# A change to a kernel

A Trainium2 kernel in raw Bass. Each change is traced through the code before it is run; then its result is given, and at the end why.

## The inputs

The reference program's inputs, by name, type and shape:

~~~text
dense_ctx: float32 [512, 16]
ids: int32 [512, 39]
tbl_0: float32 [1250, 16]
tbl_1: float32 [125000, 16]
tbl_2: float32 [1000, 16]
tbl_3: float32 [1000, 16]
tbl_4: float32 [1000, 16]
tbl_5: float32 [125000, 16]
tbl_6: float32 [1250, 16]
tbl_7: float32 [12500, 16]
tbl_8: float32 [125000, 16]
tbl_9: float32 [1250, 16]
tbl_10: float32 [1250, 16]
tbl_11: float32 [1000, 16]
tbl_12: float32 [1000, 16]
tbl_13: float32 [1000, 16]
tbl_14: float32 [1000, 16]
tbl_15: float32 [12500, 16]
tbl_16: float32 [1250, 16]
tbl_17: float32 [125000, 16]
tbl_18: float32 [12500, 16]
tbl_19: float32 [12500, 16]
tbl_20: float32 [12500, 16]
tbl_21: float32 [12500, 16]
tbl_22: float32 [1000, 16]
tbl_23: float32 [125000, 16]
tbl_24: float32 [125000, 16]
tbl_25: float32 [12500, 16]
tbl_26: float32 [12500, 16]
tbl_27: float32 [1000, 16]
tbl_28: float32 [1250, 16]
tbl_29: float32 [1250, 16]
tbl_30: float32 [12500, 16]
tbl_31: float32 [1250, 16]
tbl_32: float32 [1000, 16]
tbl_33: float32 [1250, 16]
tbl_34: float32 [1000, 16]
tbl_35: float32 [125000, 16]
tbl_36: float32 [1000, 16]
tbl_37: float32 [125000, 16]
tbl_38: float32 [1000, 16]
W_top1: float32 [400, 512]
b_top1: float32 [512]
W_top2: float32 [512, 256]
b_top2: float32 [256]
W_top3: float32 [256, 1]
L0_rec_f0: float32 [1521, 128]
L0_rec_f1: float32 [4992, 128]
L0_rec_f2: float32 [4992, 128]
~~~

## The kernel

This version passes the check below.

~~~python
from contextlib import ExitStack
import numpy as np
import concourse.bass as bass
from concourse import mybir
from concourse.alu_op_type import AluOpType as ALU
F32 = mybir.dt.float32
F32R = mybir.dt.float32r
I32 = mybir.dt.int32
ACT = mybir.ActivationFunctionType
AX_X = mybir.AxisListType.X
FIELDS = 39
EMB = 16
BATCH = 512
MAPS = 128
P = 128
SAMPLES = P // EMB
TILES = 4
CHUNKS = 4
GROUPS = BATCH // P
GROUP_TILES = TILES * CHUNKS
CHUNK = TILES * P
CHUNK_SAMPLES = TILES * SAMPLES
SHIFTS = (FIELDS + 1) // 2
SHIFT0 = FIELDS - SHIFTS + 1
PAIRS = SHIFTS * FIELDS
CROSS = PAIRS - FIELDS
BLOCK_SHIFTS = P // FIELDS
BLOCK = BLOCK_SHIFTS * FIELDS
PAIR_BLOCKS = -(-SHIFTS // BLOCK_SHIFTS)
def block_shifts(k):
    return range(BLOCK_SHIFTS * k, min(BLOCK_SHIFTS * (k + 1), SHIFTS))
def block_rows(k):
    return len(block_shifts(k)) * FIELDS
BANK_FIELDS = 4
BANKS = -(-FIELDS // BANK_FIELDS)
RING = 5
ACT_BANKS = (0, 2, 3, 5, 6, 8, 9)
DVE_BANKS = (1, 4, 7)
assert sorted(ACT_BANKS + DVE_BANKS) == list(range(BANKS))
def bank_fields(j):
    return range(BANK_FIELDS * j, min(BANK_FIELDS * (j + 1), FIELDS))
ACT_SLOT = {f: n for n, f in enumerate(f for j in ACT_BANKS for f in bank_fields(j))}
DVE_ORDER = [f for j in DVE_BANKS for f in bank_fields(j)]
SLOTS = len(ACT_SLOT) + 2
POS_CROSS1 = (0, 6, 11, 16, 21, 26, 31)
POS_CROSS1_LATE = (8, 12, 16, 20, 24, 28, 31)
POS_C1_HIGH = 33
POS_C1_LOW = 35
POS_TILE_T = 5
POS_ROWS = 28
POS_FIELD_T = (29, 32, 35, 38)
SUM_BANKS = (1, 3, 5, 8)
SUM_PARTS = len(SUM_BANKS)
POS_POOLED = 2
POS_CROSS3 = (176, 177, 178, 179, 180, 181)
POS_OUT2 = 180
POS_OUT3 = 182
POS_TOWER1 = (184, 185, 186, 187)
POS_RELU1 = 188
POS_TOWER2 = 190
POS_RELU2 = 191
POS_TOWER3 = 194
POS_Y = 195
FIRST = 4
GATHER_STEPS = 7
MLP1 = 512
MLP2 = 256
DENSE = 16
K_MLP1 = 3
def at(group, per_group, const):
    return group * per_group + const
def cin_program(nc, ids, tables, dense_t, w0_a, w0_b, w1, w2, wt1, bt1, wt2, bt2, wt3, out):
    with ExitStack() as ctx:
        def sb(name, shape, dt=F32):
            return ctx.enter_context(nc.sbuf_tensor(name, shape, dt))
        def sem(name):
            return ctx.enter_context(nc.semaphore(name))
        prod = ctx.enter_context(nc.psum_tensor("prod", [P, RING, 512], F32))
        aux = ctx.enter_context(nc.psum_tensor("aux", [P, 512], F32))
        mid = ctx.enter_context(nc.psum_tensor("mid", [P, 512], F32))
        pool_ps = ctx.enter_context(nc.psum_tensor("pool_ps", [P, 512], F32))
        ids_sb = sb("ids_sb", [P, FIELDS], I32)
        rows = sb("rows", [P, 2 * FIELDS, EMB])
        x_field = sb("x_field", [2 * FIELDS, P * EMB])
        x_col = sb("x_col", [P, CHUNKS, TILES, FIELDS])
        pair_one = sb("pair_one", [BLOCK, 2, CHUNK])
        pairs = sb("pairs", [BLOCK, 2, PAIR_BLOCKS, CHUNK])
        w0_sum = sb("w0_sum", [BLOCK, PAIR_BLOCKS, MAPS])
        w1_h = sb("w1_h", [P, FIELDS * MAPS], F32R)
        w1_l = sb("w1_l", [P, FIELDS * MAPS], F32R)
        w2_sb = sb("w2_sb", [P, FIELDS * MAPS])
        c1_h = sb("c1_h", [P, 2, CHUNK], F32R)
        c1_l = sb("c1_l", [P, 2, CHUNK], F32R)
        terms = sb("terms", [P, 2, SLOTS, MAPS])
        c2 = sb("c2", [P, 2, MAPS])
        x_diag = sb("x_diag", [P, TILES, SAMPLES, FIELDS + 1])
        pooled = sb("pooled", [P, FIELDS + 1, P])
        out1 = sb("out1", [P, P])
        out1_done = sb("out1_done", [P, P])
        out2 = sb("out2", [P, P])
        out3 = sb("out3", [P, P])
        dense_sb = sb("dense_sb", [DENSE, BATCH])
        wt1_sb = sb("wt1_sb", [P, K_MLP1, MLP1])
        wt1_d = sb("wt1_d", [DENSE, MLP1])
        wt2_sb = sb("wt2_sb", [P, MLP1 // P, MLP2])
        wt3_sb = sb("wt3_sb", [P, MLP2 // P])
        bt1_sb = sb("bt1_sb", [P, MLP1 // P])
        bt2_sb = sb("bt2_sb", [P, MLP2 // P])
        h1 = sb("h1", [P, MLP1 // P, P])
        h2 = sb("h2", [P, MLP2 // P, P])
        y_sb = sb("y_sb", [1, BATCH])
        ident = sb("ident", [P, P])
        own = sb("own", [P, SAMPLES])
        warm = sb("warm", [P, 1])
        w1_raw = pooled[:, :, :].rearrange("p f b -> p (f b)")[:, 0:FIELDS * MAPS]
        w0_a_raw = terms[:, 0, 0:PAIR_BLOCKS, :]
        w0_b_raw = terms[:, 0, PAIR_BLOCKS:2 * PAIR_BLOCKS, :]
        ids_loaded = sem("ids_loaded")
        w0_loaded = sem("w0_loaded")
        w1_loaded = sem("w1_loaded")
        w2_loaded = sem("w2_loaded")
        tower_loaded = sem("tower_loaded")
        rows_loaded = sem("rows_loaded")
        rows_doubled = sem("rows_doubled")
        consts_step = sem("consts_step")
        consts_ready = sem("consts_ready")
        w0_zeroed = sem("w0_zeroed")
        w0_ready = sem("w0_ready")
        w1_high = sem("w1_high")
        w1_ready = sem("w1_ready")
        field_t_ready = sem("field_t_ready")
        field_t_copied = sem("field_t_copied")
        tile_t_ready = sem("tile_t_ready")
        x_col_ready = sem("x_col_ready")
        one_loaded = [sem(f"one_loaded_{n}") for n in range(2)]
        other_loaded = [[sem(f"other_loaded_{n}_{k}") for k in range(PAIR_BLOCKS)] for n in range(2)]
        first_pairs_ready = sem("first_pairs_ready")
        pairs_ready = sem("pairs_ready")
        cross1_ready = sem("cross1_ready")
        c1_high = sem("c1_high")
        c1_low = sem("c1_low")
        out1_saved = sem("out1_saved")
        out1_ready = sem("out1_ready")
        prod_ready = sem("prod_ready")
        act_bank_done = sem("act_bank_done")
        dve_unit_done = sem("dve_unit_done")
        c2_ready = sem("c2_ready")
        x_diag_ready = sem("x_diag_ready")
        pool_ready = sem("pool_ready")
        pooled_saved = sem("pooled_saved")
        cross3_ready = sem("cross3_ready")
        out2_ready = sem("out2_ready")
        out3_ready = sem("out3_ready")
        h1_ready = sem("h1_ready")
        h1_saved = sem("h1_saved")
        h2_ready = sem("h2_ready")
        h2_saved = sem("h2_saved")
        y_ready = sem("y_ready")
        y_saved = sem("y_saved")
        y_stored = sem("y_stored")
        def act_count(group, t, n):
            return at(group, len(ACT_BANKS) * GROUP_TILES, len(ACT_BANKS) * t + n)
        def dve_count(group, t, n):
            return at(group, len(DVE_ORDER) * GROUP_TILES, len(DVE_ORDER) * t + n)
        def tile_count(group, t, per_tile=1):
            return at(group, per_tile * GROUP_TILES, per_tile * t)
        def chunk_count(group, c, per_chunk=1):
            return at(group, per_chunk * CHUNKS, per_chunk * c)
        def parity_count(group, c, per_chunk):
            return at(group, per_chunk * CHUNKS // 2, per_chunk * (c // 2 + 1))
        def is_first(group, c):
            return isinstance(group, int) and group == 0 and c == 0
        def wait_pairs(eng, group, c, k):
            if is_first(group, c):
                eng.wait_ge(first_pairs_ready, k + 1)
            else:
                eng.wait_ge(pairs_ready, chunk_count(group, c, PAIR_BLOCKS) + (k + 1 - PAIR_BLOCKS))
        def make_pairs(ns, c, k, done):
            n = block_rows(k)
            ns.tensor_tensor(pairs[0:n, c % 2, k, :], pairs[0:n, c % 2, k, :], pair_one[0:n, c % 2, :],
                             ALU.mult).then_inc(done, 1)
        def comes_late(group, c):
            return c % CHUNKS == 0 or isinstance(group, int) and group == 0 and c == 1
        def pool_products(group, c, i):
            todo = [(c + 1, k) for k in ((1,), (2, 3), (4, 5, 6), ())[i]]
            if i == 0 and comes_late(group, c + 1):
                todo = [(c + 1, 0)] + todo
            if i == TILES - 1 and not comes_late(group, c + 2):
                todo = todo + [(c + 2, 0)]
            return [(chunk, k) for chunk, k in todo if not (is_last(group) and chunk >= CHUNKS)]
        def run(step, eng, before):
            before()
            for t in range(FIRST):
                step(0, t)
            with eng.Fori(0, GROUPS - 1) as group:
                for t in range(FIRST, FIRST + GROUP_TILES):
                    step(group, t)
            for t in range(FIRST, GROUP_TILES):
                step(GROUPS - 1, t)
        def is_last(group):
            return isinstance(group, int) and group == GROUPS - 1
        def is_start(group, t):
            return isinstance(group, int) and group == 0 and t == 0
        block = ctx.enter_context(nc.Block())
        @block.sync
        def _(sp):
            sp.dma_start(ids_sb[:, :], ids[0:P, :]).then_inc(ids_loaded, 16)
            full, rest = (PAIR_BLOCKS - 1) * BLOCK, block_rows(PAIR_BLOCKS - 1)
            sp.dma_start(w0_a_raw[0:BLOCK, 0:PAIR_BLOCKS - 1, :],
                         w0_a[0:full, :].rearrange("(k p) m -> p k m", p=BLOCK)).then_inc(w0_loaded, 16)
            sp.dma_start(w0_a_raw[0:rest, PAIR_BLOCKS - 1, :], w0_a[full:PAIRS, :]).then_inc(w0_loaded, 16)
            sp.dma_start(w0_b_raw[0:BLOCK, 0:PAIR_BLOCKS - 1, :],
                         w0_b[0:full, :].rearrange("(k p) m -> p k m", p=BLOCK)).then_inc(w0_loaded, 16)
            sp.wait_ge(w0_zeroed, 1)
            sp.dma_start(w0_b_raw[0:CROSS - full, PAIR_BLOCKS - 1, :], w0_b[full:CROSS, :]).then_inc(w0_loaded, 16)
            sp.dma_start(w1_raw.rearrange("g (f m) -> g f m", m=MAPS),
                         w1.rearrange("(f g) m -> g f m", g=MAPS)).then_inc(w1_loaded, 16)
            sp.dma_start(w2_sb[:, :].rearrange("g (f m) -> g f m", m=MAPS),
                         w2.rearrange("(f g) m -> g f m", g=MAPS)).then_inc(w2_loaded, 16)
            sp.dma_start(wt1_sb[:, :, :], wt1[0:K_MLP1 * P, :].rearrange("(k p) m -> p k m", p=P)).then_inc(tower_loaded, 16)
            sp.dma_start(wt1_d[:, :], wt1[K_MLP1 * P:, :]).then_inc(tower_loaded, 16)
            sp.dma_start(wt2_sb[:, :, :], wt2.rearrange("(k p) m -> p k m", p=P)).then_inc(tower_loaded, 16)
            sp.dma_start(wt3_sb[:, :], wt3).then_inc(tower_loaded, 16)
            sp.dma_start(bt1_sb[:, :], bt1).then_inc(tower_loaded, 16)
            sp.dma_start(bt2_sb[:, :], bt2).then_inc(tower_loaded, 16)
            sp.dma_start(dense_sb[:, :], dense_t).then_inc(tower_loaded, 16)
            def spread_fields(group, c):
                cols = slice((c % CHUNKS) * CHUNK, (c % CHUNKS + 1) * CHUNK)
                if c % CHUNKS == 0:
                    sp.wait_ge(field_t_copied, at(group, len(POS_FIELD_T), (c // CHUNKS + 1) * len(POS_FIELD_T)))
                elif not (isinstance(group, int) and group == 0 and c < 2):
                    sp.wait_ge(cross1_ready, chunk_count(group, c - 1))
                for r in range(BLOCK_SHIFTS):
                    sp.dma_start(pair_one[r * FIELDS:(r + 1) * FIELDS, c % 2, :],
                                 x_field[0:FIELDS, cols]).then_inc(one_loaded[c % 2], 16)
                for k in range(PAIR_BLOCKS):
                    for r, t in enumerate(block_shifts(k)):
                        sp.dma_start(pairs[r * FIELDS:(r + 1) * FIELDS, c % 2, k, :],
                                     x_field[SHIFT0 + t:SHIFT0 + t + FIELDS, cols]).then_inc(other_loaded[c % 2][k], 16)
            spread_fields(0, 0)
            spread_fields(0, 1)
            with sp.Fori(0, GROUPS - 1) as group:
                sp.wait_ge(rows_loaded, at(group, 16 * FIELDS, 16 * FIELDS))
                sp.dma_start(ids_sb[:, :], ids[bass.ds(group * P + P, P), :]).then_inc(ids_loaded, 16)
                for c in range(2, 2 + CHUNKS):
                    spread_fields(group, c)
            for c in range(2, CHUNKS):
                spread_fields(GROUPS - 1, c)
            sp.wait_ge(y_saved, GROUPS)
            sp.dma_start(out, y_sb[:, :]).then_inc(y_stored, 16)
            sp.wait_ge(y_stored, 16)
        @block.gpsimd
        def _(pool):
            def gather(fields):
                for f in fields:
                    nc.gpsimd.indirect_dma_start(
                        rows[:, f, :], None, tables[f],
                        bass.IndirectOffsetOnAxis(ap=ids_sb[:, f:f + 1], axis=0)).then_inc(rows_loaded, 16)
            def products(group, c, k):
                if k == 0:
                    pool.wait_ge(one_loaded[c % 2], parity_count(group, c, 16 * BLOCK_SHIFTS))
                pool.wait_ge(other_loaded[c % 2][k], parity_count(group, c, 16 * len(block_shifts(k))))
                make_pairs(nc.gpsimd, c, k, pairs_ready)
            def before():
                nc.gpsimd.memset(ident[:, :], 0.0).then_inc(consts_step, 1)
                nc.gpsimd.memset(own[:, :], 1.0).then_inc(consts_step, 1)
                pool.wait_ge(consts_step, 2)
                nc.gpsimd.affine_select(out=ident[:, :], in_=ident[:, :], compare_op=ALU.not_equal, fill=1.0,
                                        base=0, pattern=[[-1, P]], channel_multiplier=1)
                nc.gpsimd.affine_select(out=own[:, :], in_=own[:, :], compare_op=ALU.is_ge, fill=0.0,
                                        base=0, pattern=[[-EMB, SAMPLES]], channel_multiplier=1).then_inc(consts_step, 1)
                pool.wait_ge(consts_step, 3)
                nc.gpsimd.affine_select(out=own[:, :], in_=own[:, :], compare_op=ALU.is_ge, fill=0.0,
                                        base=EMB - 1, pattern=[[EMB, SAMPLES]], channel_multiplier=-1).then_inc(consts_step, 1)
                pool.wait_ge(consts_step, 4)
                nc.gpsimd.tensor_copy(x_diag[:, :, :, FIELDS],
                                      own[:, :].unsqueeze(1).broadcast_to([P, TILES, SAMPLES])).then_inc(consts_ready, 1)
                pool.wait_ge(ids_loaded, 16)
                gather(range(FIELDS))
            per_step = -(-FIELDS // GATHER_STEPS)
            def step(group, t):
                c, i = t // TILES, t % TILES
                gathers = FIRST <= t < FIRST + GATHER_STEPS and not is_last(group)
                if gathers and t == FIRST:
                    pool.wait_ge(ids_loaded, at(group, 16, 32))
                    pool.wait_ge(field_t_ready, at(group, len(POS_FIELD_T), len(POS_FIELD_T)))
                pool.wait_ge(x_col_ready, chunk_count(group, c + 1))
                if not (isinstance(group, int) and group == 0 and t < TILES):
                    pool.wait_ge(pool_ready, tile_count(group, t - TILES + 1))
                nc.gpsimd.tensor_tensor(
                    x_diag[:, i, :, 0:FIELDS],
                    x_col[:, c % CHUNKS, i, 0:FIELDS].unsqueeze(1).broadcast_to([P, SAMPLES, FIELDS]),
                    own[:, :].unsqueeze(2).broadcast_to([P, SAMPLES, FIELDS]), ALU.mult).then_inc(x_diag_ready, 1)
                for chunk, k in pool_products(group, c, i):
                    products(group, chunk, k)
                if gathers:
                    gather(range(FIELDS)[(t - FIRST) * per_step:(t - FIRST + 1) * per_step])
            run(step, pool, before)
        @block.tensor
        def _(pe):
            def field_transposes(group, g, bank):
                pe.wait_ge(consts_ready, 1)
                if g == 0:
                    pe.wait_ge(rows_doubled, at(group, 1, 1))
                    if not (isinstance(group, int) and group == 0):
                        pe.wait_ge(x_col_ready, chunk_count(group, 0))
                elif bank is aux:
                    pe.wait_ge(field_t_copied, at(group, len(POS_FIELD_T), g))
                for d in range(4):
                    mm = pe.matmul(bank[0:2 * FIELDS, d * P:(d + 1) * P], rows[:, :, 4 * g + d], ident[:, :],
                                   start=True, stop=True)
                mm.then_inc(field_t_ready, 1)
            def tile_transposes(group, c):
                pe.wait_ge(consts_ready, 1)
                if c % CHUNKS == 0:
                    pe.wait_ge(field_t_copied, at(group, len(POS_FIELD_T), (c // CHUNKS + 1) * len(POS_FIELD_T)))
                if not is_first(group, c):
                    pe.wait_ge(x_col_ready, chunk_count(group, c))
                for i in range(TILES):
                    cols = (c % CHUNKS * TILES + i) * P
                    mm = pe.matmul(aux[:, i * FIELDS:(i + 1) * FIELDS], x_field[0:FIELDS, cols:cols + P],
                                   ident[0:FIELDS, 0:FIELDS], start=True, stop=True)
                mm.then_inc(tile_t_ready, 1)
            def cross1(group, c, k):
                if k == 0:
                    if is_first(group, c):
                        pe.wait_ge(w0_ready, 1)
                    else:
                        pe.wait_ge(out1_saved, chunk_count(group, c))
                wait_pairs(pe, group, c, k)
                n = block_rows(k)
                mm = pe.matmul(mid[:, :], w0_sum[0:n, k, :], pairs[0:n, c % 2, k, :],
                               start=(k == 0), stop=(k == PAIR_BLOCKS - 1))
                if k == PAIR_BLOCKS - 1:
                    mm.then_inc(cross1_ready, 1)
            def pool_columns(group, t):
                pe.wait_ge(c2_ready, tile_count(group, t + 1, SUM_PARTS))
                pe.wait_ge(x_diag_ready, tile_count(group, t + 1))
                if not is_start(group, t):
                    pe.wait_ge(pooled_saved, tile_count(group, t))
                n = SAMPLES * (FIELDS + 1)
                pe.matmul(pool_ps[:, 0:n], c2[:, t % 2, :],
                          x_diag[:, t % TILES, :, :].rearrange("p b f -> p (b f)"),
                          start=True, stop=True).then_inc(pool_ready, 1)
            def cross3(group, fields):
                if fields[0] == 0:
                    pe.wait_ge(pooled_saved, tile_count(group, GROUP_TILES))
                    pe.wait_ge(w2_loaded, 16)
                for f in fields:
                    mm = pe.matmul(aux[:, 0:P], w2_sb[:, f * MAPS:(f + 1) * MAPS], pooled[:, f, :],
                                   start=(f == 0), stop=(f == FIELDS - 1))
                if fields[-1] == FIELDS - 1:
                    mm.then_inc(cross3_ready, 1)
            def tower1(group, j):
                if j == 0:
                    pe.wait_ge(out3_ready, at(group, 1, 1))
                    pe.wait_ge(out1_ready, at(group, 1, 1))
                    pe.wait_ge(out2_ready, at(group, 1, 1))
                    pe.wait_ge(tower_loaded, 16 * 7)
                cols = slice(j * P, (j + 1) * P)
                for k, z in enumerate((out1_done[:, :], out2[:, :], out3[:, :])):
                    pe.matmul(aux[:, cols], wt1_sb[:, k, cols], z, start=(k == 0), stop=False)
                mm = pe.matmul(aux[:, cols], wt1_d[:, cols], dense_sb[:, bass.ds(group * P, P)],
                               start=False, stop=True)
                if j == MLP1 // P - 1:
                    mm.then_inc(h1_ready, 1)
            def tower2(group):
                pe.wait_ge(h1_saved, at(group, 1, 1))
                for j in range(MLP2 // P):
                    cols = slice(j * P, (j + 1) * P)
                    for k in range(MLP1 // P):
                        mm = pe.matmul(aux[:, cols], wt2_sb[:, k, cols], h1[:, k, :],
                                       start=(k == 0), stop=(k == MLP1 // P - 1))
                mm.then_inc(h2_ready, 1)
            def tower3(group):
                pe.wait_ge(h2_saved, at(group, 1, 1))
                for k in range(MLP2 // P):
                    mm = pe.matmul(aux[0:1, 0:P], wt3_sb[:, k:k + 1], h2[:, k, :],
                                   start=(k == 0), stop=(k == MLP2 // P - 1))
                mm.then_inc(y_ready, 1)
            def before():
                for g in range(4):
                    field_transposes(0, g, prod[:, g, :])
                tile_transposes(0, 0)
                for k in range(PAIR_BLOCKS):
                    cross1(0, 0, k)
            cross3_step = -(-FIELDS // len(POS_CROSS3))
            def step(group, t):
                c, i = t // TILES, t % TILES
                for j in range(BANKS):
                    n = BANKS * t + j
                    if i == 0 and j == 0:
                        pe.wait_ge(c1_low, chunk_count(group, c + 1))
                        if is_start(group, t):
                            pe.wait_ge(w1_ready, 1)
                    if not (isinstance(group, int) and group == 0 and n < RING):
                        tb, jb = (n - RING) // BANKS, (n - RING) % BANKS
                        if jb in ACT_BANKS:
                            pe.wait_ge(act_bank_done, act_count(group, tb, ACT_BANKS.index(jb) + 1))
                        else:
                            pe.wait_ge(dve_unit_done, dve_count(group, tb, BANK_FIELDS * (DVE_BANKS.index(jb) + 1)))
                    fs = bank_fields(j)
                    cols = slice(fs[0] * MAPS, (fs[-1] + 1) * MAPS)
                    bank = prod[:, n % RING, 0:len(fs) * MAPS]
                    high = c1_h[:, c % 2, i * P:(i + 1) * P]
                    low = c1_l[:, c % 2, i * P:(i + 1) * P]
                    pe.matmul(bank, high, w1_h[:, cols], start=True, stop=False)
                    pe.matmul(bank, high, w1_l[:, cols], start=False, stop=False)
                    pe.matmul(bank, low, w1_h[:, cols], start=False, stop=True).then_inc(prod_ready, 1)
                    pos = BANKS * i + j
                    next_chunk = not (is_last(group) and c + 1 >= CHUNKS)
                    if next_chunk:
                        positions = POS_CROSS1_LATE if comes_late(group, c + 1) else POS_CROSS1
                        if pos in positions:
                            cross1(group, c + 1, positions.index(pos))
                        if pos == POS_TILE_T:
                            tile_transposes(group, c + 1)
                    if c % CHUNKS == 2 and pos in POS_FIELD_T and not is_last(group):
                        field_transposes(group + 1, POS_FIELD_T.index(pos), aux)
                    if j == POS_POOLED and not (isinstance(group, int) and group == 0 and t < 2):
                        pool_columns(group, t - 2)
                    if n in POS_CROSS3:
                        first = POS_CROSS3.index(n) * cross3_step
                        cross3(group, range(FIELDS)[first:first + cross3_step])
                    if n in POS_TOWER1:
                        tower1(group, POS_TOWER1.index(n))
                    if n == POS_TOWER2:
                        tower2(group)
                    if n == POS_TOWER3:
                        tower3(group)
            run(step, pe, before)
            last = GROUPS - 1
            pool_columns(last, GROUP_TILES - 2)
            pool_columns(last, GROUP_TILES - 1)
            cross3(last, range(FIELDS))
            for j in range(MLP1 // P):
                tower1(last, j)
            tower2(last)
            tower3(last)
        @block.scalar
        def _(act):
            def copy_fields(group, g, bank):
                if g == 0 and not (isinstance(group, int) and group == 0):
                    act.wait_ge(pairs_ready, chunk_count(group, 0, PAIR_BLOCKS) - PAIR_BLOCKS)
                act.wait_ge(field_t_ready, at(group, 4, g + 1))
                nc.scalar.activation(
                    x_field[:, :].rearrange("f (b d) -> f d b", d=EMB)[:, 4 * g:4 * g + 4, :],
                    bank[0:2 * FIELDS, :].rearrange("f (d b) -> f d b", b=P), ACT.Copy).then_inc(field_t_copied, 1)
            def copy_columns(group, c):
                act.wait_ge(tile_t_ready, chunk_count(group, c + 1))
                nc.scalar.activation(x_col[:, c % CHUNKS, :, :],
                                     aux[:, 0:TILES * FIELDS].rearrange("p (i f) -> p i f", f=FIELDS),
                                     ACT.Copy).then_inc(x_col_ready, 1)
            def c1_highs(group, c):
                act.wait_ge(cross1_ready, chunk_count(group, c + 1))
                nc.scalar.activation(c1_h[:, c % 2, :], mid[:, :], ACT.Copy).then_inc(c1_high, 1)
            def save_pooled(group, t):
                act.wait_ge(pool_ready, tile_count(group, t + 1))
                if t == GROUP_TILES:
                    act.wait_ge(out2_ready, at(group, 1, 1))
                b = SAMPLES * (t % GROUP_TILES)
                nc.scalar.activation(
                    pooled[:, :, b:b + SAMPLES],
                    pool_ps[:, 0:SAMPLES * (FIELDS + 1)].rearrange("g (b f) -> g f b", b=SAMPLES),
                    ACT.Copy).then_inc(pooled_saved, 1)
            def save_out2(group):
                act.wait_ge(pooled_saved, tile_count(group, GROUP_TILES))
                nc.scalar.activation(out2[:, :], pooled[:, FIELDS, :], ACT.Copy).then_inc(out2_ready, 1)
            def before():
                act.wait_ge(consts_ready, 1)
                nc.scalar.activation(warm[:, :], ident[:, 0:1], ACT.Copy)
                for g in range(4):
                    copy_fields(0, g, prod[:, g, :])
                copy_columns(0, 0)
                c1_highs(0, 0)
                act.wait_ge(w0_ready, 1)
            def step(group, t):
                c, i = t // TILES, t % TILES
                for j in range(BANKS):
                    if j in ACT_BANKS:
                        if i == 0 and j == 0:
                            act.wait_ge(x_col_ready, chunk_count(group, c + 1))
                        if j == 0 and not (isinstance(group, int) and group == 0 and t < 2):
                            act.wait_ge(c2_ready, tile_count(group, t - 1, SUM_PARTS))
                        act.wait_ge(prod_ready, tile_count(group, t, BANKS) + (j + 1))
                        for f in bank_fields(j):
                            b = f % BANK_FIELDS
                            a = nc.scalar.activation(
                                terms[:, t % 2, ACT_SLOT[f], :],
                                prod[:, (BANKS * t + j) % RING, b * MAPS:(b + 1) * MAPS], ACT.Copy,
                                scale=x_col[:, c % CHUNKS, i, f:f + 1])
                        a.then_inc(act_bank_done, 1)
                    pos = BANKS * i + j
                    if not (is_last(group) and c + 1 >= CHUNKS):
                        if pos == POS_C1_HIGH:
                            c1_highs(group, c + 1)
                        if pos - 2 == POS_TILE_T:
                            copy_columns(group, c + 1)
                    if c % CHUNKS == 2 and pos - 1 in POS_FIELD_T and not is_last(group):
                        copy_fields(group + 1, POS_FIELD_T.index(pos - 1), aux)
                    if j == POS_POOLED + 2 and not (isinstance(group, int) and group == 0 and t < 2):
                        save_pooled(group, t - 2)
                    if BANKS * t + j == POS_OUT2:
                        save_out2(group)
            run(step, act, before)
            save_pooled(GROUPS - 1, GROUP_TILES - 2)
            save_pooled(GROUPS - 1, GROUP_TILES - 1)
            save_out2(GROUPS - 1)
        @block.vector
        def _(dve):
            def double_rows(group):
                dve.wait_ge(rows_loaded, at(group, 16 * FIELDS, 16 * FIELDS))
                nc.vector.tensor_copy(rows[:, FIELDS:2 * FIELDS, :],
                                      rows[:, 0:FIELDS, :]).then_inc(rows_doubled, 1)
            def c1_lows(group, c):
                dve.wait_ge(c1_high, chunk_count(group, c + 1))
                nc.vector.tensor_tensor(c1_l[:, c % 2, :], mid[:, :], c1_h[:, c % 2, :].bitcast(F32),
                                        ALU.subtract).then_inc(c1_low, 1)
                q = c % CHUNKS
                if q == 0 and c > 0:
                    keep_out1(group)
                    dve.wait_ge(out1_ready, at(group, 1, 1))
                nc.vector.tensor_reduce(out1[:, q * CHUNK_SAMPLES:(q + 1) * CHUNK_SAMPLES],
                                        mid[:, :].rearrange("m (b d) -> m b d", d=EMB), AX_X,
                                        ALU.add).then_inc(out1_saved, 1)
            def keep_out1(group):
                dve.wait_ge(out1_saved, chunk_count(group, CHUNKS))
                nc.vector.tensor_copy(out1_done[:, :], out1[:, :]).then_inc(out1_ready, 1)
            def sum_terms(group, t, part):
                dve.wait_ge(act_bank_done, act_count(group, t + 1, 0))
                dve.wait_ge(dve_unit_done, dve_count(group, t + 1, 0))
                if not (isinstance(group, int) and group == 0 and t < 2):
                    dve.wait_ge(pool_ready, tile_count(group, t - 1))
                cols = slice(part * MAPS // SUM_PARTS, (part + 1) * MAPS // SUM_PARTS)
                nc.vector.tensor_reduce(c2[:, t % 2, cols],
                                        terms[:, t % 2, :, cols].rearrange("p s m -> p m s"), AX_X,
                                        ALU.add).then_inc(c2_ready, 1)
            def save_out3(group):
                dve.wait_ge(cross3_ready, at(group, 1, 1))
                nc.vector.tensor_copy(out3[:, :], aux[:, 0:P]).then_inc(out3_ready, 1)
            def relu(ready, saved, dst, bias, n, group):
                dve.wait_ge(ready, at(group, 1, 1))
                for j in range(n):
                    v = nc.vector.tensor_scalar(dst[:, j, :], aux[:, j * P:(j + 1) * P], bias[:, j:j + 1], 0.0,
                                                ALU.add, ALU.max)
                v.then_inc(saved, 1)
            def save_y(group):
                dve.wait_ge(y_ready, at(group, 1, 1))
                nc.vector.tensor_scalar(y_sb[:, bass.ds(group * P, P)], aux[0:1, 0:P], 1.0, None,
                                        ALU.mult).then_inc(y_saved, 1)
            def before():
                nc.vector.memset(w0_b_raw[:, PAIR_BLOCKS - 1, :], 0.0).then_inc(w0_zeroed, 1)
                full = PAIR_BLOCKS - 1
                dve.wait_ge(w0_zeroed, 1)
                dve.wait_ge(w0_loaded, 16 * 4)
                parts = ((slice(0, BLOCK), slice(0, full)),
                         (slice(0, block_rows(full)), slice(full, PAIR_BLOCKS)))
                for r, k in parts:
                    v = nc.vector.tensor_tensor(w0_sum[r, k, :], w0_a_raw[r, k, :], w0_b_raw[r, k, :], ALU.add)
                v.then_inc(w0_ready, 1)
                dve.wait_ge(w1_loaded, 16)
                nc.vector.tensor_copy(w1_h[:, :], w1_raw).then_inc(w1_high, 1)
                dve.wait_ge(w1_high, 1)
                nc.vector.tensor_tensor(w1_l[:, :], w1_raw, w1_h[:, :].bitcast(F32),
                                        ALU.subtract).then_inc(w1_ready, 1)
                double_rows(0)
                dve.wait_ge(one_loaded[0], 16 * BLOCK_SHIFTS)
                for k in range(PAIR_BLOCKS):
                    dve.wait_ge(other_loaded[0][k], 16 * len(block_shifts(k)))
                    make_pairs(nc.vector, 0, k, first_pairs_ready)
                c1_lows(0, 0)
            def step(group, t):
                c, i = t // TILES, t % TILES
                for j in range(BANKS):
                    if j in DVE_BANKS:
                        if j == DVE_BANKS[0]:
                            dve.wait_ge(x_col_ready, chunk_count(group, c + 1))
                            if not (isinstance(group, int) and group == 0 and t < 2):
                                dve.wait_ge(c2_ready, tile_count(group, t - 1, SUM_PARTS))
                        dve.wait_ge(prod_ready, tile_count(group, t, BANKS) + (j + 1))
                        for f in bank_fields(j):
                            b, n = f % BANK_FIELDS, DVE_ORDER.index(f)
                            src = prod[:, (BANKS * t + j) % RING, b * MAPS:(b + 1) * MAPS]
                            x = x_col[:, c % CHUNKS, i, f:f + 1]
                            acc = terms[:, t % 2, SLOTS - 2 + n % 2, :]
                            if n < 2:
                                v = nc.vector.tensor_scalar(acc, src, x, None, ALU.mult)
                            else:
                                dve.wait_ge(dve_unit_done, dve_count(group, t, n - 1))
                                v = nc.vector.scalar_tensor_tensor(out=acc, in0=src, scalar=x, in1=acc,
                                                                   op0=ALU.mult, op1=ALU.add)
                            v.then_inc(dve_unit_done, 1)
                    if j in SUM_BANKS and not is_start(group, t):
                        sum_terms(group, t - 1, SUM_BANKS.index(j))
                    pos = BANKS * i + j
                    if not (is_last(group) and c + 1 >= CHUNKS):
                        if pos == POS_C1_LOW:
                            c1_lows(group, c + 1)
                    if c % CHUNKS == 2 and pos == POS_ROWS and not is_last(group):
                        double_rows(group + 1)
                    n = BANKS * t + j
                    if n == POS_OUT3:
                        save_out3(group)
                    if n == POS_RELU1:
                        relu(h1_ready, h1_saved, h1, bt1_sb, MLP1 // P, group)
                    if n == POS_RELU2:
                        relu(h2_ready, h2_saved, h2, bt2_sb, MLP2 // P, group)
                    if n == POS_Y:
                        save_y(group)
            run(step, dve, before)
            last = GROUPS - 1
            for part in range(SUM_PARTS):
                sum_terms(last, GROUP_TILES - 1, part)
            keep_out1(last)
            save_out3(last)
            relu(h1_ready, h1_saved, h1, bt1_sb, MLP1 // P, last)
            relu(h2_ready, h2_saved, h2, bt2_sb, MLP2 // P, last)
            save_y(last)
def kernel(**inputs):
    import concourse.bacc as bacc
    from concourse.bass_utils import run_bass_kernel_spmd
    f = np.tile(np.arange(FIELDS), SHIFTS)
    g = (f + SHIFT0 + np.repeat(np.arange(SHIFTS), FIELDS)) % FIELDS
    w0 = np.asarray(inputs["L0_rec_f0"])
    arrays = {
        "ids": np.asarray(inputs["ids"]),
        "dense_t": np.asarray(inputs["dense_ctx"]).T,
        "w0_a": w0[f * FIELDS + g],
        "w0_b": w0[(g * FIELDS + f)[:CROSS]],
        "w1": inputs["L0_rec_f1"],
        "w2": inputs["L0_rec_f2"],
        "wt1": inputs["W_top1"],
        "bt1": np.asarray(inputs["b_top1"]).reshape(MLP1 // P, P).T,
        "wt2": inputs["W_top2"],
        "bt2": np.asarray(inputs["b_top2"]).reshape(MLP2 // P, P).T,
        "wt3": np.asarray(inputs["W_top3"]).reshape(MLP2 // P, P).T,
    }
    for n in range(FIELDS):
        arrays[f"tbl_{n}"] = inputs[f"tbl_{n}"]
    arrays = {n: np.ascontiguousarray(a) for n, a in arrays.items()}
    nc = bacc.Bacc("TRN2", target_bir_lowering=False, num_devices=1)
    ap = {n: nc.dram_tensor(n, a.shape, mybir.dt.from_np(a.dtype), kind="ExternalInput").ap()
          for n, a in arrays.items()}
    out = nc.dram_tensor("y", (1, BATCH), F32, kind="ExternalOutput").ap()
    cin_program(nc, ap["ids"], [ap[f"tbl_{n}"] for n in range(FIELDS)], ap["dense_t"], ap["w0_a"], ap["w0_b"],
                ap["w1"], ap["w2"], ap["wt1"], ap["bt1"], ap["wt2"], ap["bt2"], ap["wt3"], out)
    result = run_bass_kernel_spmd(nc, [arrays], core_ids=[0])
    return result.results[0]["y"].reshape(BATCH, 1)
~~~

## The check

Each version is built for the chip and then run in the instruction-level simulator with its race detector on. The run must end, and the outputs must be finite and agree with the reference within bounds. A version can fail by a data race, a semaphore race, a deadlock, NaN or inf, wrong values, a read of memory that it has not written, or a refusal by the build. The simulator fills memory that was never written with NaN and refuses most reads of bytes that still belong to an earlier tile.

## Change 1, to the kernel above

~~~diff
--- before.py
+++ after.py
@@ -42,6 +42,7 @@
 ACT_SLOT = {f: n for n, f in enumerate(f for j in ACT_BANKS for f in bank_fields(j))}
 DVE_ORDER = [f for j in DVE_BANKS for f in bank_fields(j)]
 SLOTS = len(ACT_SLOT) + 2
+PE_SPREAD = 3
 POS_CROSS1 = (0, 6, 11, 16, 21, 26, 31)
 POS_CROSS1_LATE = (8, 12, 16, 20, 24, 28, 31)
 POS_C1_HIGH = 33
@@ -62,6 +63,7 @@
 POS_TOWER3 = 194
 POS_Y = 195
 FIRST = 4
+EARLY_ROWS = 32
 GATHER_STEPS = 7
 MLP1 = 512
 MLP2 = 256
@@ -69,7 +71,7 @@
 K_MLP1 = 3
 def at(group, per_group, const):
     return group * per_group + const
-def cin_program(nc, ids, tables, dense_t, w0_a, w0_b, w1, w2, wt1, bt1, wt2, bt2, wt3, out):
+def cin_program(nc, ids, tables, dense_t, w0_a, w0_b, w1, w2, wt1, bt1, wt2, bt2, wt3, select, out):
     with ExitStack() as ctx:
         def sb(name, shape, dt=F32):
             return ctx.enter_context(nc.sbuf_tensor(name, shape, dt))
@@ -110,6 +112,7 @@
         h2 = sb("h2", [P, MLP2 // P, P])
         y_sb = sb("y_sb", [1, BATCH])
         ident = sb("ident", [P, P])
+        select_sb = sb("select_sb", [FIELDS, PE_SPREAD + 1, BLOCK])
         own = sb("own", [P, SAMPLES])
         warm = sb("warm", [P, 1])
         w1_raw = pooled[:, :, :].rearrange("p f b -> p (f b)")[:, 0:FIELDS * MAPS]
@@ -120,6 +123,7 @@
         w1_loaded = sem("w1_loaded")
         w2_loaded = sem("w2_loaded")
         tower_loaded = sem("tower_loaded")
+        select_loaded = sem("select_loaded")
         rows_loaded = sem("rows_loaded")
         rows_doubled = sem("rows_doubled")
         consts_step = sem("consts_step")
@@ -134,6 +138,8 @@
         x_col_ready = sem("x_col_ready")
         one_loaded = [sem(f"one_loaded_{n}") for n in range(2)]
         other_loaded = [[sem(f"other_loaded_{n}_{k}") for k in range(PAIR_BLOCKS)] for n in range(2)]
+        pe_spread = sem("pe_spread")
+        one_copied = sem("one_copied")
         first_pairs_ready = sem("first_pairs_ready")
         pairs_ready = sem("pairs_ready")
         cross1_ready = sem("cross1_ready")
@@ -166,8 +172,8 @@
             return at(group, per_tile * GROUP_TILES, per_tile * t)
         def chunk_count(group, c, per_chunk=1):
             return at(group, per_chunk * CHUNKS, per_chunk * c)
-        def parity_count(group, c, per_chunk):
-            return at(group, per_chunk * CHUNKS // 2, per_chunk * (c // 2 + 1))
+        def parity_count(group, c, per_chunk, by_pe=False):
+            return at(group, per_chunk * CHUNKS // 2, per_chunk * (c // 2 + 1 - (by_pe and c % 2 == 0)))
         def is_first(group, c):
             return isinstance(group, int) and group == 0 and c == 0
         def wait_pairs(eng, group, c, k):
@@ -205,6 +211,7 @@
         @block.sync
         def _(sp):
             sp.dma_start(ids_sb[:, :], ids[0:P, :]).then_inc(ids_loaded, 16)
+            sp.dma_start(select_sb[:, :, :], select).then_inc(select_loaded, 16)
             full, rest = (PAIR_BLOCKS - 1) * BLOCK, block_rows(PAIR_BLOCKS - 1)
             sp.dma_start(w0_a_raw[0:BLOCK, 0:PAIR_BLOCKS - 1, :],
                          w0_a[0:full, :].rearrange("(k p) m -> p k m", p=BLOCK)).then_inc(w0_loaded, 16)
@@ -224,20 +231,20 @@
             sp.dma_start(bt1_sb[:, :], bt1).then_inc(tower_loaded, 16)
             sp.dma_start(bt2_sb[:, :], bt2).then_inc(tower_loaded, 16)
             sp.dma_start(dense_sb[:, :], dense_t).then_inc(tower_loaded, 16)
-            def spread_fields(group, c):
+            def spread_fields(group, c, blocks=range(PAIR_BLOCKS)):
                 cols = slice((c % CHUNKS) * CHUNK, (c % CHUNKS + 1) * CHUNK)
                 if c % CHUNKS == 0:
                     sp.wait_ge(field_t_copied, at(group, len(POS_FIELD_T), (c // CHUNKS + 1) * len(POS_FIELD_T)))
                 elif not (isinstance(group, int) and group == 0 and c < 2):
                     sp.wait_ge(cross1_ready, chunk_count(group, c - 1))
-                for r in range(BLOCK_SHIFTS):
+                for r in range(BLOCK_SHIFTS) if 0 in blocks else ():
                     sp.dma_start(pair_one[r * FIELDS:(r + 1) * FIELDS, c % 2, :],
                                  x_field[0:FIELDS, cols]).then_inc(one_loaded[c % 2], 16)
-                for k in range(PAIR_BLOCKS):
+                for k in blocks:
                     for r, t in enumerate(block_shifts(k)):
                         sp.dma_start(pairs[r * FIELDS:(r + 1) * FIELDS, c % 2, k, :],
                                      x_field[SHIFT0 + t:SHIFT0 + t + FIELDS, cols]).then_inc(other_loaded[c % 2][k], 16)
-            spread_fields(0, 0)
+            spread_fields(0, 0, range(PE_SPREAD, PAIR_BLOCKS))
             spread_fields(0, 1)
             with sp.Fori(0, GROUPS - 1) as group:
                 sp.wait_ge(rows_loaded, at(group, 16 * FIELDS, 16 * FIELDS))
@@ -258,8 +265,9 @@
                         bass.IndirectOffsetOnAxis(ap=ids_sb[:, f:f + 1], axis=0)).then_inc(rows_loaded, 16)
             def products(group, c, k):
                 if k == 0:
-                    pool.wait_ge(one_loaded[c % 2], parity_count(group, c, 16 * BLOCK_SHIFTS))
-                pool.wait_ge(other_loaded[c % 2][k], parity_count(group, c, 16 * len(block_shifts(k))))
+                    pool.wait_ge(one_loaded[c % 2], parity_count(group, c, 16 * BLOCK_SHIFTS, by_pe=True))
+                pool.wait_ge(other_loaded[c % 2][k],
+                             parity_count(group, c, 16 * len(block_shifts(k)), by_pe=k < PE_SPREAD))
                 make_pairs(nc.gpsimd, c, k, pairs_ready)
             def before():
                 nc.gpsimd.memset(ident[:, :], 0.0).then_inc(consts_step, 1)
@@ -301,14 +309,17 @@
             def field_transposes(group, g, bank):
                 pe.wait_ge(consts_ready, 1)
                 if g == 0:
-                    pe.wait_ge(rows_doubled, at(group, 1, 1))
+                    pe.wait_ge(rows_doubled, at(group, 1, 2))
                     if not (isinstance(group, int) and group == 0):
                         pe.wait_ge(x_col_ready, chunk_count(group, 0))
                 elif bank is aux:
                     pe.wait_ge(field_t_copied, at(group, len(POS_FIELD_T), g))
                 for d in range(4):
-                    mm = pe.matmul(bank[0:2 * FIELDS, d * P:(d + 1) * P], rows[:, :, 4 * g + d], ident[:, :],
-                                   start=True, stop=True)
+                    dst, src = bank[0:2 * FIELDS, d * P:(d + 1) * P], rows[:, :, 4 * g + d]
+                    if d == 0 and not isinstance(group, int):
+                        mm = pe.matmul(dst, src, ident[:, :], start=True, stop=True)
+                    else:
+                        mm = pe.transpose(dst, src, ident[:, :])
                 mm.then_inc(field_t_ready, 1)
             def tile_transposes(group, c):
                 pe.wait_ge(consts_ready, 1)
@@ -381,6 +392,11 @@
             def before():
                 for g in range(4):
                     field_transposes(0, g, prod[:, g, :])
+                pe.wait_ge(select_loaded, 16)
+                pe.wait_ge(field_t_copied, 4)
+                for n in range(PE_SPREAD + 1):
+                    pe.matmul(prod[0:BLOCK, n, :], select_sb[:, n, :], x_field[0:FIELDS, 0:CHUNK],
+                              start=True, stop=True).then_inc(pe_spread, 1)
                 tile_transposes(0, 0)
                 for k in range(PAIR_BLOCKS):
                     cross1(0, 0, k)
@@ -471,6 +487,8 @@
                 nc.scalar.activation(warm[:, :], ident[:, 0:1], ACT.Copy)
                 for g in range(4):
                     copy_fields(0, g, prod[:, g, :])
+                act.wait_ge(pe_spread, 1)
+                nc.scalar.activation(pair_one[:, 0, :], prod[0:BLOCK, 0, :], ACT.Copy).then_inc(one_copied, 1)
                 copy_columns(0, 0)
                 c1_highs(0, 0)
                 act.wait_ge(w0_ready, 1)
@@ -508,10 +526,10 @@
             save_out2(GROUPS - 1)
         @block.vector
         def _(dve):
-            def double_rows(group):
-                dve.wait_ge(rows_loaded, at(group, 16 * FIELDS, 16 * FIELDS))
-                nc.vector.tensor_copy(rows[:, FIELDS:2 * FIELDS, :],
-                                      rows[:, 0:FIELDS, :]).then_inc(rows_doubled, 1)
+            def double_rows(group, first, last):
+                dve.wait_ge(rows_loaded, at(group, 16 * FIELDS, 16 * last))
+                nc.vector.tensor_copy(rows[:, FIELDS + first:FIELDS + last, :],
+                                      rows[:, first:last, :]).then_inc(rows_doubled, 1)
             def c1_lows(group, c):
                 dve.wait_ge(c1_high, chunk_count(group, c + 1))
                 nc.vector.tensor_tensor(c1_l[:, c % 2, :], mid[:, :], c1_h[:, c % 2, :].bitcast(F32),
@@ -563,11 +581,17 @@
                 dve.wait_ge(w1_high, 1)
                 nc.vector.tensor_tensor(w1_l[:, :], w1_raw, w1_h[:, :].bitcast(F32),
                                         ALU.subtract).then_inc(w1_ready, 1)
-                double_rows(0)
-                dve.wait_ge(one_loaded[0], 16 * BLOCK_SHIFTS)
+                double_rows(0, 0, EARLY_ROWS)
+                double_rows(0, EARLY_ROWS, FIELDS)
+                dve.wait_ge(one_copied, 1)
                 for k in range(PAIR_BLOCKS):
-                    dve.wait_ge(other_loaded[0][k], 16 * len(block_shifts(k)))
-                    make_pairs(nc.vector, 0, k, first_pairs_ready)
+                    if k < PE_SPREAD:
+                        dve.wait_ge(pe_spread, k + 2)
+                        nc.vector.tensor_tensor(pairs[:, 0, k, :], prod[0:BLOCK, k + 1, :], pair_one[:, 0, :],
+                                                ALU.mult).then_inc(first_pairs_ready, 1)
+                    else:
+                        dve.wait_ge(other_loaded[0][k], 16 * len(block_shifts(k)))
+                        make_pairs(nc.vector, 0, k, first_pairs_ready)
                 c1_lows(0, 0)
             def step(group, t):
                 c, i = t // TILES, t % TILES
@@ -597,7 +621,7 @@
                         if pos == POS_C1_LOW:
                             c1_lows(group, c + 1)
                     if c % CHUNKS == 2 and pos == POS_ROWS and not is_last(group):
-                        double_rows(group + 1)
+                        double_rows(group + 1, 0, FIELDS)
                     n = BANKS * t + j
                     if n == POS_OUT3:
                         save_out3(group)
@@ -622,11 +646,14 @@
     f = np.tile(np.arange(FIELDS), SHIFTS)
     g = (f + SHIFT0 + np.repeat(np.arange(SHIFTS), FIELDS)) % FIELDS
     w0 = np.asarray(inputs["L0_rec_f0"])
+    members = np.concatenate([f[:BLOCK], g[:PE_SPREAD * BLOCK]]).reshape(PE_SPREAD + 1, BLOCK)
+    select = (members == np.arange(FIELDS)[:, None, None]).astype(np.float32)
     arrays = {
         "ids": np.asarray(inputs["ids"]),
         "dense_t": np.asarray(inputs["dense_ctx"]).T,
         "w0_a": w0[f * FIELDS + g],
         "w0_b": w0[(g * FIELDS + f)[:CROSS]],
+        "select": select,
         "w1": inputs["L0_rec_f1"],
         "w2": inputs["L0_rec_f2"],
         "wt1": inputs["W_top1"],
@@ -643,6 +670,7 @@
           for n, a in arrays.items()}
     out = nc.dram_tensor("y", (1, BATCH), F32, kind="ExternalOutput").ap()
     cin_program(nc, ap["ids"], [ap[f"tbl_{n}"] for n in range(FIELDS)], ap["dense_t"], ap["w0_a"], ap["w0_b"],
-                ap["w1"], ap["w2"], ap["wt1"], ap["bt1"], ap["wt2"], ap["bt2"], ap["wt3"], out)
+                ap["w1"], ap["w2"], ap["wt1"], ap["bt1"], ap["wt2"], ap["bt2"], ap["wt3"],
+                ap["select"], out)
     result = run_bass_kernel_spmd(nc, [arrays], core_ids=[0])
     return result.results[0]["y"].reshape(BATCH, 1)
~~~

### Trace

1. The hunks in order.
- `PE_SPREAD = 3` and `EARLY_ROWS = 32` are new constants; `select` is a new argument.
- `select_sb` is `[39, 4, 117]` fp32, 1872 bytes a partition.
- Semaphores `select_loaded`, `pe_spread` and `one_copied` are new.
- `parity_count` gains `by_pe`.
- SP loads `select`, and `spread_fields(0, 0, range(3, 7))` no longer loads `pair_one` or blocks 0 to 2 for chunk 0.
- The GPSIMD waits take `by_pe`.
- `field_transposes` waits for `rows_doubled` plus 2 and uses `pe.transpose`.
- PE `before` adds four matmuls into `prod` banks 0 to 3.
- ACT copies bank 0 into `pair_one[:, 0, :]`.
- `double_rows` takes a range and is called twice for group 0.
- DVE multiplies blocks 0 to 2 out of PSUM.
- The host builds `select`.

2. Space. Summing the tensors gives about 198,688 bytes before and 200,560 after, against roughly 208 KiB (212,992). The margin is above 5 KiB, so the tensor fits. PSUM is unchanged at 5 + 3 = 8 banks.

3. Values of `select`. BLOCK = 3*39 = 117, and `members` is `f[:117]` followed by `g[:351]`, reshaped to (4, 117). Row 0 picks field p % 39, which the three `pair_one` DMAs used to place. Row k+1, at p = r*39 + f, picks (f + 20 + 3k + r) % 39. The removed DMA read `x_field[SHIFT0 + t + f]` with SHIFT0 = 20, and rows 39 to 77 hold the doubled fields. The values match. The layout `[39, 4, 117]` agrees with `select_sb`.

4. Operands of the spread matmul. The stationary operand is `[39, 117]`, the moving one `x_field[0:39, 0:512]`, and the output `[117, 512]` fp32 is one bank. All three start at partition 0. `pe.wait_ge(select_loaded, 16)` covers the only DMA on that semaphore, and `field_t_copied` 4 covers both the writes of `x_field` and ACT's reads of banks 0 to 3 before they are overwritten.

5. Is there a bank conflict among PE, ACT and DVE? ACT reads bank 0 after `pe_spread` 1, while PE goes on to bank 1. DVE reads bank k+1 after `pe_spread` k+2: k=0 reads bank 1 after 2, k=2 reads bank 3 after 4. PE increments on each matmul, and the Trainium skill's TensorE page says matmuls complete in program order. Each bank is therefore finished when it is read. The DVE product has one PSUM input and one SBUF input, which is legal.

6. Does the main loop overwrite banks 0 to 3 too soon? Steps n < 5 have no ring wait, but n = 0 waits `c1_low` 1. That follows `c1_high`, which follows `cross1_ready`, which needs `first_pairs_ready` up to 7. Those increments follow DVE's reads of banks 1 to 3, and DVE had waited `one_copied`, which follows ACT's read of bank 0. The chain covers all four banks.

7. Counts under `by_pe`. For chunk 2 of group 0, `one_loaded[0]` is expected at 48*(1+1-1) = 48: chunk 2's three DMAs alone. For chunk 4 it is 48*(2+1-1) = 96, chunks 2 and 4. For loop group 1, chunk 4, it is 96 + 96 = 192, four even chunks (2, 4, 6, 8). Blocks 3 to 6 keep their old totals, since chunk 0 still loads them; odd chunks are untouched. DVE no longer waits `one_loaded[0]`, replaced by `one_copied`. The chunk 2 refill of `pair_one` waits `cross1_ready` 1, after chunk 0's products.

8. Could the start deadlock? ACT's copy of bank 0 waits for PE, and PE waits for ACT's four field copies, which precede it in ACT's stream. DVE waits for ACT, and PE's `cross1(0, 0, 0)` waits for DVE. No cycle appears.

9. Count of `rows_doubled`. Group 0 sees two increments and waits 2. In the loop, `field_transposes(group + 1, ...)` waits group + 3; for group 0 that is 3, met by the one full `double_rows(group + 1, 0, FIELDS)`. At group 2 the wait is 5 and the increments are 2 + 3 = 5. These agree.

10. Transposes. The input is `[128, 78]` fp32 and the output `[78, 128]` fp32, matching in dtype. In the loop the first write to `aux` is still a `start=True` matmul, so later columns are overwritten whichever flag `pe.transpose` carries. In `before` each bank is touched for the first time; how the builder flags the transpose is not printed. The next matmul there has `start=True`, so nothing depends on the bits afterwards.

11. The split doubling. `gather(range(FIELDS))` issues 39 indirect DMAs back to back, each `.then_inc(rows_loaded, 16)`, with no wait among them. Before, the only waits took the total, 16*39 = 624 per group. Now `double_rows(0, 0, EARLY_ROWS)` waits `16 * last` = 512 while up to 39 DMAs are in flight, then reads `rows[:, 0:32, :]`. Does 512 mean that fields 0 to 31 have landed?

12. Each DMA raises the semaphore as 16 engines finish independently. The Trainium skill's DMA page says that when DMAs in flight share a semaphore, a wait for a multiple of 16 can pass early, because a later DMA's engine completions fill the count. Fields 32 to 38 can give up to 112 of the 512. For instance, field 31 may lack one engine's increment while field 32 has supplied one. Issue on one GPSIMD queue does not help: the page says nothing orders DMAs across the 16 engines. No other wait separates fields 0 to 31 from the last seven.

13. Consequence. The wait for 512 can be met by different sets of increments, and the copy's read of `rows[:, 0:32, :]` is not ordered after every gather into it. The second call waits 624, the full total, but does not redo the first copy. Stale bytes would go to `rows[:, 39:71, :]` and on into `x_field`. Other partial sums were avoided: `other_loaded` has a semaphore for each block and parity, and `ids_loaded` 32 follows a `rows_loaded` wait.

14. Weighing. The arithmetic, PSUM order and counts of the spread all close. The remaining fault is the partial wait on `rows_loaded`, at the start of the run, before any output. It is an ambiguous wait by its form on every schedule, while the stale read behind it is only possible. A semaphore race is expected to be reported first, with a data race on `rows` the next candidate. The version would pass if the detector takes gathers of one queue as completing in order, which the skill denies for the chip.

Verdict before the run: it fails with a semaphore race (chance of passing: 37 in 100).

### Result

The version failed with a semaphore race.

~~~text
SemaphoreRace: DVE (I-4656) waits for semaphore $106 rows_loaded >= 512, which can be met by Pool (I-297) (incremented it to 16), Pool (I-300) (incremented it to 32), Pool (I-303) (incremented it to 48), Pool (I-306) (incremented it to 64), Pool (I-309) (incremented it to 80), Pool (I-312) (incremented it to 96), Pool (I-315) (incremented it to 112), Pool (I-318) (incremented it to 128), Pool (I-321) (incremented it to 144), Pool (I-324) (incremented it to 160), Pool (I-327) (incremented it to 176), Pool (I-330) (incremented it to 192), Pool (I-333) (incremented it to 208), Pool (I-336) (incremented it to 224), Pool (I-339) (incremented it to 240), Pool (I-342) (incremented it to 256), Pool (I-345) (incremented it to 272), Pool (I-348) (incremented it to 288), Pool (I-351) (incremented it to 304), Pool (I-354) (incremented it to 320), Pool (I-357) (incremented it to 336), Pool (I-360) (i
~~~

## Trying a fix

Steps 11 and 12 found it: `rows_loaded >= 512` is DVE's wait in `double_rows(0, 0, EARLY_ROWS)`; the listed Pool increments are the gathers, and the message is cut. A separate semaphore for fields below 32 makes each wait a full total while keeping the split.

~~~diff
--- before.py
+++ after.py
@@ -125,4 +125,5 @@
         tower_loaded = sem("tower_loaded")
         select_loaded = sem("select_loaded")
+        early_loaded = sem("early_loaded")
         rows_loaded = sem("rows_loaded")
         rows_doubled = sem("rows_doubled")
@@ -248,5 +249,6 @@
             spread_fields(0, 1)
             with sp.Fori(0, GROUPS - 1) as group:
-                sp.wait_ge(rows_loaded, at(group, 16 * FIELDS, 16 * FIELDS))
+                sp.wait_ge(early_loaded, at(group, 16 * EARLY_ROWS, 16 * EARLY_ROWS))
+                sp.wait_ge(rows_loaded, at(group, 16 * (FIELDS - EARLY_ROWS), 16 * (FIELDS - EARLY_ROWS)))
                 sp.dma_start(ids_sb[:, :], ids[bass.ds(group * P + P, P), :]).then_inc(ids_loaded, 16)
                 for c in range(2, 2 + CHUNKS):
@@ -263,5 +265,6 @@
                     nc.gpsimd.indirect_dma_start(
                         rows[:, f, :], None, tables[f],
-                        bass.IndirectOffsetOnAxis(ap=ids_sb[:, f:f + 1], axis=0)).then_inc(rows_loaded, 16)
+                        bass.IndirectOffsetOnAxis(ap=ids_sb[:, f:f + 1], axis=0)).then_inc(
+                            early_loaded if f < EARLY_ROWS else rows_loaded, 16)
             def products(group, c, k):
                 if k == 0:
@@ -528,5 +531,8 @@
         def _(dve):
             def double_rows(group, first, last):
-                dve.wait_ge(rows_loaded, at(group, 16 * FIELDS, 16 * last))
+                if first < EARLY_ROWS:
+                    dve.wait_ge(early_loaded, at(group, 16 * EARLY_ROWS, 16 * EARLY_ROWS))
+                if last > EARLY_ROWS:
+                    dve.wait_ge(rows_loaded, at(group, 16 * (FIELDS - EARLY_ROWS), 16 * (FIELDS - EARLY_ROWS)))
                 nc.vector.tensor_copy(rows[:, FIELDS + first:FIELDS + last, :],
                                       rows[:, first:last, :]).then_inc(rows_doubled, 1)
~~~

Each group now adds 512 to `early_loaded` and 112 to `rows_loaded`, and SP and DVE wait for those totals. Later gathers wait for `ids_loaded` and `field_t_ready`, which follow both waits, so no uncounted gather can fill them. One more semaphore is a small cost. The remaining risk is a fault that the first message hid, perhaps in the transposes or the spread; their counts and bank order close in the trace. Chance of passing: 88 in 100.

The patched version passed the check.

The run confirms that full totals on two semaphores satisfy the check; like every version here, it was not run on a chip. The patch cures the fault: 512 on `early_loaded` can be met only once all the gathers of fields 0 to 31 have finished. It gives up no part of the change, since the first copy still need not wait for fields 32 to 38. No other place needs mending.

## Why change 1 failed

The rule comes from the Trainium skill's DMA page: DMAs in flight that share a semaphore can pass a partial wait early, and nothing orders DMAs across the 16 engines. Before the change, both waits on `rows_loaded` asked for a multiple of 624, everything issued so far.

By that page the run could go wrong on a chip: the copy may read rows not yet written, and the wrong values would pass into `x_field`. This was not run on a chip.

The trace in hindsight. Steps 11 and 12 decided it. Recounted, the 192 of step 7 and the group + 3 of step 9 hold.

Step 14 left open whether the detector takes gathers of one queue as completing in order; the message settles that it does not. The data race on `rows` that it ranked next is not shown by the failing run, and the patched version removes its cause as well. Step 10 left the flag of `pe.transpose` open; the patched version keeps those lines and passes, which does not print the flag but shows that the simulator accepts them.

To carry over. When a change splits one wait on a semaphore shared by several DMAs in flight into an earlier, smaller count, check whether later DMAs can fill that count. Where they are ordered neither after the wait nor after the increments that it counts, either add such an order or give the early part its own semaphore, awaited at its full total, and recount every other wait on the old one.
